# A change to a kernel

A Trainium2 kernel in raw Bass. Each change is traced through the code before it is run; then its result is given, and at the end why.

## The inputs

From the reference program:

~~~python
kernel_name = 'mk_vit_tower_cls_d1_tok_img256_r4_5b6f8b'
~~~

The reference program's inputs, by name, type and shape:

~~~text
x: float32 [64, 1, 112, 112]
cls_tok: float32 [1, 1, 64]
L0_tok_W: float32 [7, 64]
L0_tok_b: float32 [64]
L0_attn_qkv_w: float32 [192, 64]
L0_attn_qkv_b: float32 [192]
L0_attn_proj_w: float32 [64, 64]
L0_attn_proj_b: float32 [64]
L0_attn_logit_scale: float32 [8]
L0_attn_mlp1_w: float32 [96, 2]
L0_attn_mlp1_b: float32 [96]
L0_attn_mlp2_w: float32 [8, 96]
L0_attn_mlp2_b: float32 [8]
L0_ffn_Wq_pk: float32 [64, 512]
L0_ffn_pk_keys: float32 [2, 64, 8, 32]
L0_ffn_Wq: float32 [64, 512]
L0_ffn_keys_table: float32 [32768, 64]
L0_ffn_values_table: float32 [32768, 64]
L0_ffn_Wo: float32 [512, 64]
~~~

## The kernel

This version passes the check below. Parts that the changes do not touch are left out, as marked.

~~~python
from contextlib import ExitStack
import numpy as np
import concourse.bass as bass
from concourse import mybir
F32 = mybir.dt.float32
F32R = mybir.dt.float32r
ALU = mybir.AluOpType
ACT = mybir.ActivationFunctionType
AX = mybir.AxisListType
B, IMG, C = 64, 112, 64
GRID = 8
L = GRID * GRID + 1
H, HD = 8, 8
META = 96
NK, DK, TOPK = 64, 32, 16
NB = 8
T = NB * L
ITERS = B // NB
HALF = T // 2
TT, NT = T // 5, 5
CH = NK * NK // 128
UNITS = CH
R0 = 4
R1 = 3
NCAND = R0 * TOPK + (TOPK - R0) * R1
LOWEST = -3.0e38
MASKED = -1.0e30
EXP_CAP = 80.0
ROUNDING = 2.0 ** -20
EPS = 1e-5
SCALE2 = float(C) ** -0.5
def shape_constants():
# ... lines 33 to 46 left out
    filters = np.concatenate([r2 @ lo2 @ lo1, r2 @ hi2 @ lo1, r1 @ lo1, r1 @ hi1])
# ... lines 48 to 66 left out
def build(nc, d):
    with ExitStack() as ctx:
        def sb(name, shape, dt=F32):
            return ctx.enter_context(nc.sbuf_tensor(name, shape, dt))
        body_sems = []
        def bsem(name):
            s = ctx.enter_context(nc.semaphore(name))
            body_sems.append(s)
            return s
        image_in = bsem("image_in")
        rows_mm, rows_out = bsem("rows_mm"), bsem("rows_out")
        maps_mm, maps_out = bsem("maps_mm"), bsem("maps_out")
        tok_mm, cls_set, h1_ready = bsem("tok_mm"), bsem("cls_set"), bsem("h1_ready")
        cen_mm, sq_ready, var_mm, std_ready, ln_ready = (
            bsem("cen_mm"), bsem("sq_ready"), bsem("var_mm"), bsem("std_ready"), bsem("ln_ready"))
        qk_mm, qk_out, qk_sq, nrm_mm, nrm_ready, qk_unit = (
            bsem("qk_mm"), bsem("qk_out"), bsem("qk_sq"), bsem("nrm_mm"), bsem("nrm_ready"), bsem("qk_unit"))
        v_mm, v_out, kx_ready = bsem("v_mm"), bsem("v_out"), bsem("kx_ready")
        s_mm, s_sub, s_exp, pt_mm, pt_out = (
            bsem("s_mm"), bsem("s_sub"), bsem("s_exp"), bsem("pt_mm"), bsem("pt_out"))
        o_mm, o_out, ot_mm, ot_out, proj_mm, h2_ready = (
            bsem("o_mm"), bsem("o_out"), bsem("ot_mm"), bsem("ot_out"), bsem("proj_mm"), bsem("h2_ready"))
        dve_link = bsem("dve_link")
# ... lines 90 to 95 stand in the diff
            bsem("q2_mm"), bsem("q2_out"), bsem("s2_mm"), bsem("s2_sub"), bsem("s2_exp"),
            bsem("p2_ready"), bsem("pt2_mm"), bsem("pt2_out"))
        v2_mm, v2_out, o2_mm, o2_out, ffn_mm, ffn_added = (
            bsem("v2_mm"), bsem("v2_out"), bsem("o2_mm"), bsem("o2_out"), bsem("ffn_mm"), bsem("ffn_added"))
        y_mm, y_out, y_stored = bsem("y_mm"), bsem("y_out"), bsem("y_stored")
        def sem(name):
            return ctx.enter_context(nc.semaphore(name))
        consts_in, spread_in = sem("consts_in"), sem("spread_in")
# ... lines 104 to 106 left out
        iter_end, iter_clear = sem("iter_end"), sem("iter_clear")
        table = sb("table", [128, H, CH, 128])
        spread = sb("spread", [128, CH * 128], F32R)
# ... lines 110 to 116 stand in the diff
        head_mask = sb("head_mask", [C, H])
        w_qk, b_qk = sb("w_qk", [C, 128]), sb("b_qk", [128, 1])
        w_v, b_v = sb("w_v", [C, C]), sb("b_v", [L, C])
        w_proj, b_proj = sb("w_proj", [C, C]), sb("b_proj", [C, 1])
        q_scale = sb("q_scale", [C, 1])
        rel, mlp1, mlp2 = sb("rel", [3, 2 * L - 1]), sb("mlp1", [3, META]), sb("mlp2", [META + 1, H])
        hid = sb("hid", [META + 1, 2 * L - 1])
        pos_bias = sb("pos_bias", [L, H, L])
        causal = sb("causal", [L, L])
        pk_q, pk_k = (table[0:DK, H - 2, 0:8, :].rearrange("p c n -> p (c n)").rearrange("p (g n) -> p g n", g=16),
                      table[0:DK, H - 2, 8:16, :].rearrange("p c n -> p (c n)").rearrange("p (g n) -> p g n", g=16))
        w_sim = sb("w_sim", [C, H, 2 * NK])
# ... lines 129 to 154 stand in the diff
            return ps[0:parts, k:k + 2, 0:n]
        def halves(ap):
            return ap.rearrange("p (s t) -> p s t", s=2)
        def both(eng_mm, bank, parts, lhsT, rhs, sem_):
            for s in range(2):
                mm = eng_mm(ps[0:parts, bank + s, 0:HALF], lhsT, rhs[:, s * HALF:(s + 1) * HALF],
                            start=True, stop=True)
            mm.then_inc(sem_, 1)
        x_v = d["x"].rearrange("b c y x -> y (b c) x")
        out_v = d["out"].rearrange("(i j) n c -> i (j n) c", j=NB).rearrange("i (t p) c -> i p t c", p=TT)
        consts = [(ident, "ident"), (filters, "filters"), (tok_b, "tok_b"), (cls_tok, "cls_tok"),
                  (center, "center"), (mean, "mean"), (head_sum, "head_sum"), (head_mask, "head_mask"),
                  (w_qk, "w_qk"), (b_qk, "b_qk"), (w_v, "w_v"), (b_v, "b_v"), (w_proj, "w_proj"),
# ... lines 168 to 179 stand in the diff
            sp.dma_start(spread_f, d["spread"]).then_inc(spread_in, 16)
            for h in range(H - 2):
                sp.dma_start(table[:, h, :, :].rearrange("p c n -> p (c n)"), d["table"][:, h, :])\
                  .then_inc(tables_in[h], 16)
            sp.wait_ge(consts_in, 16 * N_CONSTS)
            sp.wait_ge(spread_in, 16)
            sp.wait_ge(set_mm, 2)
            sp.wait_ge(set_dve, 2)
# ... lines 188 to 190 left out
            with sp.Fori(0, ITERS) as it:
                sp.dma_start(image, x_v[:, bass.ds(it * NB, NB), :]).then_inc(image_in, 16)
                sp.wait_ge(y_out, 1)
                sp.dma_start(out_v[bass.ds(it, 1), :, :, :].rearrange("i p t c -> (i p) t c"),
                             y_sb.rearrange("p (t c) -> p t c", t=NT)).then_inc(y_stored, 16)
                sp.wait_ge(y_stored, 16)
                sp.drain().then_inc(iter_end, 1)
                sp.wait_ge(iter_clear, it + 1)
                sp.nop(nofuse=True)
        @block.gpsimd
        def _(pool):
# ... lines 202 to 215 stand in the diff
                    pool.sem_clear(s)
                pool.nop().then_inc(iter_clear, 1)
        @block.tensor
        def _(pe):
            mm = nc.tensor.matmul
            tr = nc.tensor.transpose
            pe.wait_ge(consts_in, 16 * N_CONSTS)
            mm(ps[0:META, 0, 0:2 * L - 1], mlp1[:, :], rel[:, :], start=True, stop=True).then_inc(set_mm, 1)
            for g in range(2 * H):
                last = mm(ps[0:C, 2 + g // 8, (g % 8) * NK:(g % 8 + 1) * NK], pk_q[:, g, :], pk_k[:, g, :],
                          start=True, stop=True)
            last.then_inc(set_mm, 1)
            pe.wait_ge(set_act, 1)
            pe.wait_ge(set_dve, 1)
            for m in range(L):
                last = mm(ps[0:L, 4 + m // NK, (m % NK) * H:(m % NK + 1) * H], hid[:, L - 1 - m:2 * L - 1 - m],
                          mlp2[:, :], start=True, stop=True)
            last.then_inc(set_mm, 1)
            pe.wait_ge(set_act, 4)
            with pe.Fori(0, ITERS) as it:
                pe.wait_ge(image_in, 16)
                for b in range(NB):
# ... lines 238 to 250 stand in the diff
                        pe.wait_ge(h1_ready, 1)
                        pe.wait_ge(cls_set, 1)
                    else:
                        pe.wait_ge(h2_ready, 1)
                    both(mm, 0, C, center[:, :], h_sb[:, :], cen_mm)
                    pe.wait_ge(sq_ready, n + 1)
                    both(mm, 2, C, mean[:, :], s2[0:C, :], var_mm)
                layernorm(0)
                pe.wait_ge(ln_ready, 1)
                both(mm, 4, 128, w_qk[:, :], xh[:, :], qk_mm)
                for b in range(NB):
                    last = mm(ps[0:L, 0, b * C:(b + 1) * C], xh[:, b * L:(b + 1) * L], w_v[:, :],
                              start=True, stop=True)
                last.then_inc(v_mm, 1)
                pe.wait_ge(qk_sq, 1)
                both(mm, 6, 128, head_sum[:, :], s2[:, :], nrm_mm)
                def a1_scores(b):
                    pe.wait_ge(kx_ready, b + 1)
# ... lines 269 to 275 stand in the diff
                                  kx[:, b % 2, 4 * s:4 * s + 4, :].rearrange("p h m -> p (h m)"), start=True, stop=True)
                    last.then_inc(s_mm, 1)
                def a1_turn(b):
# ... lines 279 to 281 left out
                    e = expo[0:L, b % 2, :].rearrange("p (h m) -> p h m", h=H)
                    for h in range(H):
                        last = tr(ps[0:L, 4 + h // 4, (h % 4) * L:(h % 4 + 1) * L], e[:, h, :], ident[0:L, 0:L])
                    last.then_inc(pt_mm, 1)
                def a1_values(b):
# ... lines 287 to 290 left out
                    for h in range(H):
                        last = mm(ps[0:L, 6, h * HD:(h + 1) * HD], pt[:, h, :], v2[:, b, h * HD:(h + 1) * HD],
                                  start=True, stop=True)
                    last.then_inc(o_mm, 1)
                def a1_back(b):
# ... lines 296 to 298 left out
                    tr(ps[0:C, 7, 0:L], s2[0:L, (b % 2) * C:(b % 2 + 1) * C], ident[0:L, 0:L]).then_inc(ot_mm, 1)
# ... lines 300 to 310 left out
                both(mm, 0, C, w_proj[:, :], o2[0:C, :], proj_mm)
                layernorm(1)
                pe.wait_ge(ln_ready, 2)
                def scores(h, t):
# ... lines 315 to 331 stand in the diff
                    s, cp = u // (CH // 2), u % (CH // 2)
                    if u == 0:
                        pe.wait_ge(st_ready, NT * (h + 1))
                    if g >= 2:
                        pe.wait_ge(w_ready, g - 1)
                    for k in range(2):
                        w = spread[:, (2 * cp + k) * 128:(2 * cp + k + 1) * 128]
                        o = ps[0:128, 2 * (g % 2) + k, 0:HALF]
                        mm(o, w, st_hi[:, h % 2, s * HALF:(s + 1) * HALF], start=True, stop=False)
                        last = mm(o, w, st_lo[:, h % 2, s * HALF:(s + 1) * HALF], start=False, stop=True)
                    last.then_inc(a_ready, 1)
                def add_rows(g):
                    h, u = g // UNITS, g % UNITS
                    cp = u % (CH // 2)
                    pe.wait_ge(w_ready, g + 1)
                    pe.wait_ge(tables_in[h], 16)
                    if cp == 0 and g > 0:
# ... lines 349 to 355 stand in the diff
                    if u == 0:
                        if h > 0:
                            pe.wait_ge(ffn_added, h)
                        both(mm, 6, C, w_q2[:, h * C:(h + 1) * C], xh[:, :], q2_mm)
                    if u == 2:
                        pe.wait_ge(q2_out, h + 1)
                        pe.wait_ge(kv_ready, 2 * h + 2)
                        for b in range(NB):
# ... lines 364 to 388 stand in the diff
                    for u in range(UNITS):
                        g = hh * UNITS + u
                        if 0 <= g + 1 < H * UNITS:
# ... lines 392 to 401 stand in the diff
                for t in range(NT):
                    last = tr(ps[0:TT, 6, t * C:(t + 1) * C], h_sb[:, t * TT:(t + 1) * TT], ident[0:C, 0:C])
                last.then_inc(y_mm, 1)
# ... lines 405 to 407 left out
        def _(act):
            A = nc.scalar.activation
            act.wait_ge(set_mm, 1)
            A(hid[0:META, :], ps[0:META, 0, 0:2 * L - 1], ACT.Relu).then_inc(set_act, 1)
            act.wait_ge(set_mm, 2)
            A(w_sim[:, :, :].rearrange("p h n -> p (h n)"),
              ps[0:C, 2:4, :].rearrange("p a n -> p (a n)"), ACT.Copy).then_inc(set_act, 1)
            act.wait_ge(set_mm, 3)
            A(pos_bias[:, :, 0:NK], ps[0:L, 4, :].rearrange("p (m h) -> p h m", h=H), ACT.Copy)\
                .then_inc(set_act, 1)
            A(pos_bias[:, :, NK:L], ps[0:L, 5, 0:H].rearrange("p (m h) -> p h m", h=H), ACT.Copy)\
                .then_inc(set_act, 1)
            act.wait_ge(set_dve, 3)
            A(q_scale[:, :], q_scale[:, :], ACT.Exp).then_inc(set_act, 1)
            with act.Fori(0, ITERS) as it:
# ... lines 423 to 429 stand in the diff
                tok = ps[0:C, 6, :].rearrange("p (j b i) -> p j b i", j=GRID, b=NB)
                for j in range(GRID):
                    last = A(h_tok[:, j, :, :], tok[:, j, :, :], ACT.Identity, bias=tok_b[:, 0:1])
                last.then_inc(h1_ready, 1)
                def layernorm(n):
                    act.wait_ge(cen_mm, n + 1)
                    A(halves(s2[0:C, :]), pair(0, C), ACT.Square).then_inc(sq_ready, 1)
                    act.wait_ge(eps_set, 1)
                    act.wait_ge(var_mm, n + 1)
                    A(halves(pt2[0:C, :]), pair(2, C), ACT.Sqrt, bias=eps[0:C, 0:1]).then_inc(std_ready, 1)
                layernorm(0)
                act.wait_ge(qk_mm, 1)
                A(halves(q2[:, :]), pair(4, 128), ACT.Identity, bias=b_qk[:, 0:1]).then_inc(qk_out, 1)
                act.wait_ge(qk_out, 1)
                A(s2[:, :], q2[:, :], ACT.Square).then_inc(qk_sq, 1)
                act.wait_ge(nrm_mm, 1)
# ... lines 446 to 452 stand in the diff
                    if b >= 2:
                        act.wait_ge(o_mm, b - 1)
                    A(halves(kv[0:L, b % 2, :]), pair(4, L), ACT.Copy).then_inc(pt_out, 1)
                def a1_back(b):
                    act.wait_ge(ot_mm, b + 1)
                    A(o2[0:C, b * L:(b + 1) * L], ps[0:C, 7, 0:L], ACT.Copy).then_inc(ot_out, 1)
# ... lines 459 to 464 left out
                        a1_back(slot - 3)
                layernorm(1)
# ... lines 467 to 480 stand in the diff
                    if h >= 2 and t == 0:
                        act.wait_ge(kv_ready, 2 * h - 2)
                    A(rz_row[:, h % 2, t * TT:(t + 1) * TT], ps[0:128, 5, 256:256 + TT], ACT.Copy)
                    A(st_hi[:, h % 2, t * TT:(t + 1) * TT], ps[0:128, 5, 128:128 + TT], ACT.Copy)\
# ... lines 485 to 519 stand in the diff
                act.wait_ge(pt2_mm, H)
                A(y_sb, ps[0:TT, 6, 0:NT * C], ACT.Copy).then_inc(y_out, 1)
# ... lines 522 to 524 left out
        def _(dve):
            V = nc.vector
# ... lines 527 to 529 left out
            dve.wait_ge(consts_in, 16 * N_CONSTS)
# ... lines 531 to 533 left out
            with dve.Fori(0, ITERS) as it:
                links = [0]
                def link(ins):
                    ins.then_inc(dve_link, 1)
                    links[0] += 1
                    dve.wait_ge(dve_link, links[0])
                V.tensor_copy(h_sb[:, :].rearrange("p (b n) -> p b n", b=NB)[:, :, 0:1],
                              cls_tok[:, 0:1].unsqueeze(1).to_broadcast([C, NB, 1])).then_inc(cls_set, 1)
# ... lines 542 to 548 left out
                V.tensor_tensor(v2[:, :, :], ps[0:L, 0, :].rearrange("p (b c) -> p b c", b=NB),
                                b_v[:, :].unsqueeze(1).to_broadcast([L, NB, C]), ALU.add).then_inc(v_out, 1)
                dve.wait_ge(nrm_ready, 1)
                link(V.tensor_scalar(pt2[:, :], pt2[:, :], 1e-12, None, ALU.max))
                link(V.reciprocal(o2[:, :], pt2[:, :]))
                V.scalar_tensor_tensor(out=qn, in0=q2[0:C, :], scalar=q_scale[:, 0:1], in1=o2[0:C, :],
                                       op0=ALU.mult, op1=ALU.mult).then_inc(qk_unit, 1)
                V.tensor_tensor(kn, q2[C:128, :], o2[C:128, :], ALU.mult).then_inc(qk_unit, 1)
                def a1_shift(b):
                    dve.wait_ge(s_mm, b + 1)
                    if b >= 2:
                        dve.wait_ge(pt_mm, b - 1)
# ... lines 561 to 571 stand in the diff
                    link(V.tensor_reduce(red[:, b % 2, H:2 * H], e, AX.X, ALU.add))
                    link(V.reciprocal(red[:, b % 2, H:2 * H], red[:, b % 2, H:2 * H]))
                def a1_scale(b):
# ... lines 575 to 577 left out
                    V.tensor_tensor(s2[0:L, (b % 2) * C:(b % 2 + 1) * C].rearrange("p (h d) -> p h d", h=H),
# ... lines 579 to 581 left out
                for slot in range(NB + 4):
                    if 2 <= slot <= NB + 1:
                        a1_scale(slot - 2)
                    if slot < NB:
                        a1_shift(slot)
                    if 1 <= slot <= NB:
                        a1_sum(slot - 1)
                dve.wait_ge(proj_mm, 1)
# ... lines 590 to 632 stand in the diff
                    V.tensor_tensor(st_lo[:, h % 2, t * TT:(t + 1) * TT], ps[0:128, 5, 128:128 + TT],
                                    st_hi[:, h % 2, t * TT:(t + 1) * TT].bitcast(F32), ALU.subtract)\
# ... lines 635 to 644 stand in the diff
                    dve.wait_ge(out_done, (CH // 2) * (k + 1))
                    V.tensor_tensor(kv[:, h % 2, s * HALF:(s + 1) * HALF], ps[0:128, 4, 0:HALF],
                                    rz_row[:, h % 2, s * HALF:(s + 1) * HALF], ALU.mult).then_inc(kv_ready, 1)
                def attend(h, u):
                    s = s2[0:L, :].rearrange("p (b m) -> p b m", b=NB)
                    if u == 3:
                        dve.wait_ge(s2_mm, h + 1)
                        for k in range(2):
                            last = V.tensor_tensor(
                                s[:, 4 * k:4 * k + 4, :], ps[0:L, 6 + k, 0:HALF].rearrange("p (b m) -> p b m", b=4),
# ... lines 655 to 672 stand in the diff
                for hh in range(-1, H + 1):
                    for u in range(UNITS):
                        g = hh * UNITS + u
                        if 0 <= hh < H:
                            mask_unit(g)
# ... lines 678 to 695 stand in the diff
                dve.wait_ge(iter_clear, it + 1)
def kernel(x, cls_tok, L0_tok_W, L0_tok_b, L0_attn_qkv_w, L0_attn_qkv_b, L0_attn_proj_w, L0_attn_proj_b,
           L0_attn_logit_scale, L0_attn_mlp1_w, L0_attn_mlp1_b, L0_attn_mlp2_w, L0_attn_mlp2_b,
           L0_ffn_Wq_pk, L0_ffn_pk_keys, L0_ffn_Wq, L0_ffn_keys_table, L0_ffn_values_table, L0_ffn_Wo):
    import concourse.bacc as bacc
    from concourse.bass_utils import run_bass_kernel_spmd as run
# ... lines 702 to 716 stand in the diff
        "w_proj": a["L0_attn_proj_w"].T, "b_proj": col(a["L0_attn_proj_b"]),
        "q_scale": col(np.repeat(a["L0_attn_logit_scale"], HD)),
        "mlp1": np.concatenate([a["L0_attn_mlp1_w"].T, a["L0_attn_mlp1_b"][None]]),
        "mlp2": np.concatenate([a["L0_attn_mlp2_w"].T, a["L0_attn_mlp2_b"][None]]),
        "w_q2": a["L0_ffn_Wq"],
        "w_o2": a["L0_ffn_Wo"].reshape(H, C, C).transpose(1, 0, 2).reshape(C, H * C),
        "pk_q": a["L0_ffn_Wq_pk"].reshape(C, 2, H, DK).transpose(3, 2, 1, 0).reshape(DK, 2 * H, C),
        "pk_k": a["L0_ffn_pk_keys"].transpose(3, 2, 0, 1).reshape(DK, 2 * H, NK),
# ... lines 725 to 736 left out
~~~

## The check

Each version is built for the chip and then run in the instruction-level simulator with its race detector on. The run must end, and the outputs must be finite and agree with the reference within bounds. A version can fail by a data race, a semaphore race, a deadlock, NaN or inf, wrong values, a read of memory that it has not written, or a refusal by the build. The simulator fills memory that was never written with NaN and refuses most reads of bytes that still belong to an earlier tile.

## Change 1, to the kernel above

~~~diff
--- before.py
+++ after.py
@@ -90,6 +90,10 @@
         sc_mm, sc_out, shift_ready, z_ready, rz_ready, st_mm, hi_ready, st_ready = (
             bsem("sc_mm"), bsem("sc_out"), bsem("shift_ready"), bsem("z_ready"), bsem("rz_ready"),
             bsem("st_mm"), bsem("hi_ready"), bsem("st_ready"))
+        pool_link, best_ready, cand_ready, top_ready = (
+            bsem("pool_link"), bsem("best_ready"), bsem("cand_ready"), bsem("top_ready"))
+        sc_shifted = bsem("sc_shifted")
+        s_add, s_red, s2_red, s2_sum = bsem("s_add"), bsem("s_red"), bsem("s2_red"), bsem("s2_sum")
         a_ready, e_ready, w_ready, out_done, kv_ready = (
             bsem("a_ready"), bsem("e_ready"), bsem("w_ready"), bsem("out_done"), bsem("kv_ready"))
         q2_mm, q2_out, s2_mm, s2_sub, s2_exp, p2_ready, pt2_mm, pt2_out = (
@@ -110,7 +114,7 @@
         spread_f = table[:, H - 1, :, :].rearrange("p c n -> p (c n)")
         ident = sb("ident", [128, 128])
         filters = sb("filters", [IMG, 32])
-        w_tok = sb("w_tok", [32, GRID, 4, C])
+        w_tok = sb("w_tok", [128, GRID, C])
         tok_b, cls_tok = sb("tok_b", [C, 1]), sb("cls_tok", [C, 1])
         center, mean = sb("center", [C, C]), sb("mean", [C, C])
         head_sum = sb("head_sum", [128, 128])
@@ -129,26 +133,26 @@
         w_q2, w_o2 = sb("w_q2", [C, H * C]), sb("w_o2", [C, H, C])
         eps = sb("eps", [128, 1])
         h_sb, xh = sb("h_sb", [C, T]), sb("xh", [C, T])
+        wts = sb("wts", [128, 3, T])
         expo = sb("expo", [128, 2, T])
-        wts = sb("wts", [128, 2, T])
         kv = sb("kv", [128, 2, T])
         rz_row = sb("rz_row", [128, 2, T])
         st_hi, st_lo = sb("st_hi", [128, 2, T], F32R), sb("st_lo", [128, 2, T], F32R)
         q2, s2, pt2, o2 = sb("q2", [128, T]), sb("s2", [128, T]), sb("pt2", [128, T]), sb("o2", [128, T])
         v2 = sb("v2", [L, NB, C])
-        sc = sb("sc", [TT, 2, 2 * NK])
-        best = sb("best", [TT, 2, TOPK])
-        rest = sb("rest", [TT, NCAND])
-        cand = sb("cand", [TT, NCAND])
-        top = sb("top", [TT, 2, 24])
-        stat = sb("stat", [TT, 2, 4])
+        sc = sb("sc", [TT, 4, 2 * NK])
+        best = sb("best", [TT, 2, 2, TOPK])
+        rest = sb("rest", [TT, 2, NK])
+        cand, cand_rest = sb("cand", [TT, NCAND]), sb("cand_rest", [TT, NCAND])
+        top = sb("top", [TT, 4, 24])
+        stat = sb("stat", [TT, 4, 4])
         cand_e = sb("cand_e", [TT, TOPK])
         red = sb("red", [L, 2, 16])
         image = kv[0:IMG, :, :].rearrange("p a t -> p (a t)")[:, 0:NB * IMG].rearrange("p (b x) -> p b x", b=NB)
         rows = expo[0:IMG, 0, 0:NB * 32]
-        maps = expo[0:32, 1, 0:NB * 32]
+        maps = expo[:, 1, 0:NB * GRID]
         qn, kn = rz_row[0:C, 0, :], rz_row[0:C, 1, :]
-        kx = wts[0:C, :, :].rearrange("p a (h m) -> p a h m", h=H)
+        kx = wts[0:C, 0:2, :].rearrange("p a (h m) -> p a h m", h=H)
         y_sb = s2[0:TT, 0:NT * C]
         ps = ctx.enter_context(nc.psum_tensor("ps", [128, 8, 512], F32))
         def pair(k, parts, n=HALF):
@@ -168,12 +172,15 @@
                   (b_proj, "b_proj"), (q_scale, "q_scale"), (rel, "rel"), (mlp1, "mlp1"), (mlp2, "mlp2"),
                   (causal, "causal"), (w_q2, "w_q2")]
         N_CONSTS = len(consts) + 4
+        def tile_at(u, step):
+            t = (u - step) // 4
+            return t if (u - step) % 4 == 0 and 0 <= t < NT else None
         block = ctx.enter_context(nc.Block())
         @block.sync
         def _(sp):
             for tile, name in consts:
                 sp.dma_start(tile[:, :], d[name]).then_inc(consts_in, 16)
-            sp.dma_start(w_tok[:, :, :, :].rearrange("p j r c -> p (j r c)"), d["w_tok"]).then_inc(consts_in, 16)
+            sp.dma_start(w_tok[:, :, :].rearrange("p j c -> p (j c)"), d["w_tok"]).then_inc(consts_in, 16)
             sp.dma_start(w_o2[:, :, :].rearrange("p h c -> p (h c)"), d["w_o2"]).then_inc(consts_in, 16)
             sp.dma_start(pk_q, d["pk_q"]).then_inc(consts_in, 16)
             sp.dma_start(pk_k, d["pk_k"]).then_inc(consts_in, 16)
@@ -202,14 +209,73 @@
             nc.gpsimd.memset(eps[:, :], EPS).then_inc(eps_set, 1)
             pool.wait_ge(consts_in, 16 * N_CONSTS)
             with pool.Fori(0, ITERS) as it:
-                for b in range(NB):
+                links = [0]
+                def link(ins):
+                    ins.then_inc(pool_link, 1)
+                    links[0] += 1
+                    pool.wait_ge(pool_link, links[0])
+                P = nc.gpsimd
+                def spread_keys(b):
                     pool.wait_ge(qk_unit, 2)
                     if b >= 2:
                         pool.wait_ge(s_mm, b - 1)
-                    nc.gpsimd.tensor_tensor(
-                        kx[:, b % 2, :, :],
-                        kn[:, b * L:(b + 1) * L].unsqueeze(1).to_broadcast([C, H, L]),
-                        head_mask[:, :].unsqueeze(2).to_broadcast([C, H, L]), ALU.mult).then_inc(kx_ready, 1)
+                    P.tensor_tensor(kx[:, b % 2, :, :],
+                                    kn[:, b * L:(b + 1) * L].unsqueeze(1).to_broadcast([C, H, L]),
+                                    head_mask[:, :].unsqueeze(2).to_broadcast([C, H, L]), ALU.mult)\
+                        .then_inc(kx_ready, 1)
+                def a1_shift(b):
+                    pool.wait_ge(s_red, b + 1)
+                    e = expo[0:L, b % 2, :].rearrange("p (h m) -> p h m", h=H)
+                    P.tensor_tensor(e, e, red[:, b % 2, 0:H].unsqueeze(2).to_broadcast([L, H, L]), ALU.subtract)\
+                        .then_inc(s_sub, 1)
+                for b in range(NB + 1):
+                    if b < NB:
+                        spread_keys(b)
+                    if b >= 1:
+                        a1_shift(b - 1)
+                def candidates(h, t):
+                    n = NT * h + t
+                    pool.wait_ge(best_ready, 6 * (n + 1))
+                    if n >= 1:
+                        pool.wait_ge(top_ready, 5 * (n - 1) + 2)
+                    b0, b1 = best[:, n % 2, 0, :], best[:, n % 2, 1, :]
+                    P.tensor_tensor(cand[:, 0:R0 * TOPK].rearrange("p (a b) -> p a b", a=R0),
+                                    b0[:, 0:R0].unsqueeze(2).to_broadcast([TT, R0, TOPK]),
+                                    b1.unsqueeze(1).to_broadcast([TT, R0, TOPK]), ALU.add)
+                    P.tensor_tensor(cand[:, R0 * TOPK:NCAND].rearrange("p (a b) -> p a b", b=R1),
+                                    b0[:, R0:TOPK].unsqueeze(2).to_broadcast([TT, TOPK - R0, R1]),
+                                    b1[:, 0:R1].unsqueeze(1).to_broadcast([TT, TOPK - R0, R1]), ALU.add)\
+                        .then_inc(cand_ready, 1)
+                def threshold(h, t):
+                    n = NT * h + t
+                    tp, st = top[:, n % 4, :], stat[:, n % 4, :]
+                    pool.wait_ge(top_ready, 5 * (n + 1))
+                    P.tensor_scalar(st[:, 1:2], tp[:, 15:16], tp[:, 16:17], -0.5, ALU.add, ALU.mult)
+                    link(P.tensor_scalar(st[:, 0:1], st[:, 0:1], ROUNDING, tp[:, 15:16], ALU.mult, ALU.subtract))
+                    link(P.tensor_scalar(st[:, 0:1], st[:, 0:1], st[:, 1:2], tp[:, 0:1], ALU.min, ALU.add))
+                    P.tensor_scalar(st[:, 1:2], st[:, 0:1], EXP_CAP, tp[:, 0:1], ALU.min, ALU.subtract)\
+                        .then_inc(shift_ready, 1)
+                    pool.wait_ge(shift_ready, n + 1)
+                    P.tensor_scalar(sc[:, n % 4, 0:NK], sc[:, n % 4, 0:NK], st[:, 1:2], None, ALU.add)\
+                        .then_inc(sc_shifted, 1)
+                def attend(h, u):
+                    s = s2[0:L, :].rearrange("p (b m) -> p b m", b=NB)
+                    if u == 5:
+                        pool.wait_ge(s2_red, h + 1)
+                        P.tensor_tensor(s, s, red[:, 0, 0:NB].unsqueeze(2).to_broadcast([L, NB, L]), ALU.subtract)\
+                            .then_inc(s2_sub, 1)
+                    if u == 10:
+                        pool.wait_ge(s2_sum, h + 1)
+                        P.tensor_tensor(s, s, red[:, 0, NB:2 * NB].unsqueeze(2).to_broadcast([L, NB, L]), ALU.mult)\
+                            .then_inc(p2_ready, 1)
+                for hh in range(-1, H + 1):
+                    for u in range(UNITS):
+                        if hh + 1 < H and tile_at(u, 4) is not None:
+                            candidates(hh + 1, tile_at(u, 4))
+                        if hh + 1 < H and tile_at(u, 10) is not None:
+                            threshold(hh + 1, tile_at(u, 10))
+                        if hh >= 1:
+                            attend(hh - 1, u)
                 pool.wait_ge(iter_end, it * 4 + 4)
                 pool.nop(nofuse=True)
                 for s in body_sems:
@@ -238,13 +304,14 @@
                     last = mm(ps[0:IMG, 6, b * 32:(b + 1) * 32], image[:, b, :], filters[:, :], start=True, stop=True)
                 last.then_inc(rows_mm, 1)
                 pe.wait_ge(rows_out, 1)
-                mm(ps[0:32, 7, 0:NB * 32], filters[:, :], rows, start=True, stop=True).then_inc(maps_mm, 1)
+                rows_v = rows.rearrange("p (b r i) -> p b r i", b=NB, r=4)
+                for r in range(4):
+                    last = mm(ps[32 * r:32 * r + 32, 7, 0:NB * GRID], filters[:, :], rows_v[:, :, r, :],
+                              start=True, stop=True)
+                last.then_inc(maps_mm, 1)
                 pe.wait_ge(maps_out, 1)
-                maps_v = maps.rearrange("p (b r i) -> p b r i", b=NB, r=4)
                 for j in range(GRID):
-                    for r in range(4):
-                        last = mm(ps[0:C, 6, j * 64:(j + 1) * 64], w_tok[:, j, r, :], maps_v[:, :, r, :],
-                                  start=(r == 0), stop=(r == 3))
+                    last = mm(ps[0:C, 6, j * 64:(j + 1) * 64], w_tok[:, j, :], maps, start=True, stop=True)
                 last.then_inc(tok_mm, 1)
                 def layernorm(n):
                     if n == 0:
@@ -269,7 +336,7 @@
                     if b == 0:
                         pe.wait_ge(v_out, 1)
                     if b >= 2:
-                        pe.wait_ge(s_sub, 2 * b - 3)
+                        pe.wait_ge(s_add, b - 1)
                     bank = 2 * (b % 2)
                     for s in range(2):
                         last = mm(ps[0:L, bank + s, 0:HALF], qn[:, b * L:(b + 1) * L],
@@ -315,17 +382,17 @@
                     n = NT * h + t
                     if n >= 1:
                         pe.wait_ge(sc_out, n)
-                    if n >= 2:
-                        pe.wait_ge(st_ready, n - 1)
+                        pe.wait_ge(st_ready, NT * h + max(0, t - 3))
                     mm(ps[0:TT, 5, 0:128], xh[:, t * TT:(t + 1) * TT], w_sim[:, h, :],
                        start=True, stop=True).then_inc(sc_mm, 1)
                 def turn_scores(h, t):
                     n = NT * h + t
+                    pe.wait_ge(sc_shifted, n + 1)
                     pe.wait_ge(rz_ready, n + 1)
-                    if t < NT - 1:
-                        pe.wait_ge(sc_out, n + 2)
-                    tr(ps[0:128, 5, 128:128 + TT], sc[:, n % 2, :], ident[0:TT, 0:TT])
-                    mm(ps[0:128, 5, 256:256 + TT], stat[:, n % 2, 3:4].to_broadcast([TT, 128]), ident[0:TT, 0:TT],
+                    pe.wait_ge(sc_out, NT * h + min(t + 4, NT))
+                    pe.wait_ge(st_ready, n)
+                    tr(ps[0:128, 5, 128:128 + TT], sc[:, n % 4, :], ident[0:TT, 0:TT])
+                    mm(ps[0:128, 5, 256:256 + TT], stat[:, n % 4, 3:4].to_broadcast([TT, 128]), ident[0:TT, 0:TT],
                        start=True, stop=True).then_inc(st_mm, 1)
                 def spread_scores(g):
                     h, u = g // UNITS, g % UNITS
@@ -349,7 +416,7 @@
                         pe.wait_ge(kv_ready, g // (CH // 2))
                     for k in range(2):
                         last = mm(ps[0:128, 4, 0:HALF], table[:, h, 2 * cp + k, :],
-                                  wts[:, g % 2, k * HALF:(k + 1) * HALF],
+                                  wts[:, g % 3, k * HALF:(k + 1) * HALF],
                                   start=(cp == 0 and k == 0), stop=(cp == CH // 2 - 1 and k == 1))
                     last.then_inc(out_done, 1)
                 def attend(h, u):
@@ -364,25 +431,25 @@
                             last = mm(ps[0:L, 6 + b // 4, (b % 4) * L:(b % 4 + 1) * L], q2[0:C, b * L:(b + 1) * L],
                                       kv[0:C, h % 2, b * L:(b + 1) * L], start=True, stop=True)
                         last.then_inc(s2_mm, 1)
-                    if u == 10:
+                    if u == 12:
                         pe.wait_ge(p2_ready, h + 1)
                         for b in range(NB):
                             last = tr(ps[0:L, 6 + b // 4, (b % 4) * L:(b % 4 + 1) * L],
                                       s2[0:L, b * L:(b + 1) * L], ident[0:L, 0:L])
                         last.then_inc(pt2_mm, 1)
-                    if u == 12:
+                    if u == 14:
                         pe.wait_ge(pt2_out, h + 1)
                         for b in range(NB):
                             last = tr(ps[0:L, 6, b * C:(b + 1) * C], kv[C:128, h % 2, b * L:(b + 1) * L],
                                       ident[C:128, C:128])
                         last.then_inc(v2_mm, 1)
-                    if u == 14:
+                    if u == 16:
                         pe.wait_ge(v2_out, h + 1)
                         for b in range(NB):
                             last = mm(ps[0:C, 6 + b // 4, (b % 4) * L:(b % 4 + 1) * L], v2[:, b, :],
                                       pt2[0:L, b * L:(b + 1) * L], start=True, stop=True)
                         last.then_inc(o2_mm, 1)
-                    if u == 16:
+                    if u == 18:
                         pe.wait_ge(o2_out, h + 1)
                         both(mm, 6, C, w_o2[:, h, :], o2[0:C, :], ffn_mm)
                 for hh in range(-1, H + 1):
@@ -392,10 +459,10 @@
                             spread_scores(g + 1)
                         if 0 <= g - 1 < H * UNITS:
                             add_rows(g - 1)
-                        if hh + 1 < H and u % 5 == 0 and u // 5 < NT:
-                            scores(hh + 1, u // 5)
-                        if hh + 1 < H and u >= 6 and (u - 6) % 5 == 0 and (u - 6) // 5 < NT:
-                            turn_scores(hh + 1, (u - 6) // 5)
+                        if hh + 1 < H and tile_at(u, 0) is not None:
+                            scores(hh + 1, tile_at(u, 0))
+                        if hh + 1 < H and tile_at(u, 12) is not None:
+                            turn_scores(hh + 1, tile_at(u, 12))
                         if hh >= 1:
                             attend(hh - 1, u)
                 pe.wait_ge(ffn_added, H)
@@ -423,7 +490,7 @@
                 act.wait_ge(rows_mm, 1)
                 A(rows, ps[0:IMG, 6, 0:NB * 32], ACT.Copy).then_inc(rows_out, 1)
                 act.wait_ge(maps_mm, 1)
-                A(maps, ps[0:32, 7, 0:NB * 32], ACT.Copy).then_inc(maps_out, 1)
+                A(maps, ps[0:128, 7, 0:NB * GRID], ACT.Copy).then_inc(maps_out, 1)
                 act.wait_ge(tok_mm, 1)
                 h_tok = h_sb[:, :].rearrange("p (b n) -> p b n", b=NB)[:, :, 1:L]\
                     .rearrange("p b (i j) -> p j b i", j=GRID)
@@ -446,7 +513,7 @@
                 act.wait_ge(ln_ready, 1)
                 A(halves(pt2[:, :]), pair(6, 128), ACT.Sqrt).then_inc(nrm_ready, 1)
                 def a1_exp(b):
-                    act.wait_ge(s_sub, 2 * b + 2)
+                    act.wait_ge(s_sub, b + 1)
                     A(expo[0:L, b % 2, :], expo[0:L, b % 2, :], ACT.Exp).then_inc(s_exp, 1)
                 def a1_turned(b):
                     act.wait_ge(pt_mm, b + 1)
@@ -467,14 +534,14 @@
                 def scores(h, t):
                     n = NT * h + t
                     act.wait_ge(sc_mm, n + 1)
-                    if n >= 2:
-                        act.wait_ge(st_mm, n - 1)
-                    A(sc[:, n % 2, :], ps[0:TT, 5, 0:128], ACT.Copy).then_inc(sc_out, 1)
+                    if n >= 4:
+                        act.wait_ge(st_mm, n - 3)
+                    A(sc[:, n % 4, :], ps[0:TT, 5, 0:128], ACT.Copy).then_inc(sc_out, 1)
                 def partition_sum(h, t):
                     n = NT * h + t
                     act.wait_ge(shift_ready, n + 1)
-                    A(cand_e[:, :], top[:, n % 2, 0:TOPK], ACT.Exp, bias=stat[:, n % 2, 1:2],
-                      accum_out=stat[:, n % 2, 2:3]).then_inc(z_ready, 1)
+                    A(cand_e[:, :], top[:, n % 4, 0:TOPK], ACT.Exp, bias=stat[:, n % 4, 1:2],
+                      accum_out=stat[:, n % 4, 2:3]).then_inc(z_ready, 1)
                 def turned_scores(h, t):
                     n = NT * h + t
                     act.wait_ge(st_mm, n + 1)
@@ -485,35 +552,35 @@
                         .then_inc(hi_ready, 1)
                 def exp_unit(g):
                     act.wait_ge(a_ready, g + 1)
-                    if g >= 2:
-                        act.wait_ge(w_ready, g - 1)
-                    A(halves(expo[:, g % 2, :]), pair(2 * (g % 2), 128), ACT.Exp).then_inc(e_ready, 1)
+                    if g >= 3:
+                        act.wait_ge(out_done, g - 2)
+                    A(halves(wts[:, g % 3, :]), pair(2 * (g % 2), 128), ACT.Exp).then_inc(e_ready, 1)
                 def attend(h, u):
                     if u == 0:
                         act.wait_ge(q2_mm, h + 1)
                         A(halves(q2[0:C, :]), pair(6, C), ACT.Copy, scale=SCALE2).then_inc(q2_out, 1)
-                    if u == 6:
+                    if u == 7:
                         act.wait_ge(s2_sub, h + 1)
                         A(s2[0:L, :], s2[0:L, :], ACT.Exp).then_inc(s2_exp, 1)
-                    if u == 10:
+                    if u == 12:
                         act.wait_ge(pt2_mm, h + 1)
                         A(halves(pt2[0:L, :]), pair(6, L), ACT.Copy).then_inc(pt2_out, 1)
-                    if u == 12:
+                    if u == 14:
                         act.wait_ge(v2_mm, h + 1)
                         A(v2[:, :, :].rearrange("p b c -> p (b c)"), ps[0:L, 6, :], ACT.Copy).then_inc(v2_out, 1)
-                    if u == 14:
+                    if u == 16:
                         act.wait_ge(o2_mm, h + 1)
                         A(halves(o2[0:C, :]), pair(6, C), ACT.Copy).then_inc(o2_out, 1)
                 for hh in range(-1, H + 1):
                     for u in range(UNITS):
                         if 0 <= hh < H:
                             exp_unit(hh * UNITS + u)
-                        if hh + 1 < H and u % 5 == 0 and u // 5 < NT:
-                            scores(hh + 1, u // 5)
-                        if hh + 1 < H and u >= 5 and (u - 5) % 5 == 0 and (u - 5) // 5 < NT:
-                            partition_sum(hh + 1, (u - 5) // 5)
-                        if hh + 1 < H and u >= 6 and (u - 6) % 5 == 0 and (u - 6) // 5 < NT:
-                            turned_scores(hh + 1, (u - 6) // 5)
+                        if hh + 1 < H and tile_at(u, 0) is not None:
+                            scores(hh + 1, tile_at(u, 0))
+                        if hh + 1 < H and tile_at(u, 11) is not None:
+                            partition_sum(hh + 1, tile_at(u, 11))
+                        if hh + 1 < H and tile_at(u, 12) is not None:
+                            turned_scores(hh + 1, tile_at(u, 12))
                         if hh >= 1:
                             attend(hh - 1, u)
                 act.wait_ge(y_mm, 1)
@@ -561,11 +628,9 @@
                     e = expo[0:L, b % 2, :].rearrange("p (h m) -> p h m", h=H)
                     V.tensor_tensor(halves(expo[0:L, b % 2, :]), pair(2 * (b % 2), L),
                                     halves(pos_bias[:, :, :].rearrange("p h m -> p (h m)")), ALU.add)\
-                        .then_inc(s_sub, 1)
-                    dve.wait_ge(s_sub, 2 * b + 1)
-                    link(V.tensor_reduce(red[:, b % 2, 0:H], e, AX.X, ALU.max))
-                    V.tensor_tensor(e, e, red[:, b % 2, 0:H].unsqueeze(2).to_broadcast([L, H, L]), ALU.subtract)\
-                        .then_inc(s_sub, 1)
+                        .then_inc(s_add, 1)
+                    dve.wait_ge(s_add, b + 1)
+                    V.tensor_reduce(red[:, b % 2, 0:H], e, AX.X, ALU.max).then_inc(s_red, 1)
                 def a1_sum(b):
                     dve.wait_ge(s_exp, b + 1)
                     e = expo[0:L, b % 2, :].rearrange("p (h m) -> p h m", h=H)
@@ -590,43 +655,44 @@
                 V.scalar_tensor_tensor(out=halves(h_sb[:, :]), in0=pair(0, C), scalar=b_proj[:, 0:1],
                                        in1=halves(h_sb[:, :]), op0=ALU.add, op1=ALU.add).then_inc(h2_ready, 1)
                 layernorm(1)
-                def best16(h, t, side):
-                    n = NT * h + t
-                    dve.wait_ge(sc_out, n + 1)
-                    s = sc[:, n % 2, side * NK:(side + 1) * NK]
-                    link(V.max(best[:, side, 0:8], s))
-                    link(V.match_replace(rest[:, 0:NK], best[:, side, 0:8], s, LOWEST))
-                    link(V.max(best[:, side, 8:16], rest[:, 0:NK]))
-                def candidates(h, t):
-                    n = NT * h + t
-                    V.tensor_tensor(cand[:, 0:R0 * TOPK].rearrange("p (a b) -> p a b", a=R0),
-                                    best[:, 0, 0:R0].unsqueeze(2).to_broadcast([TT, R0, TOPK]),
-                                    best[:, 1, :].unsqueeze(1).to_broadcast([TT, R0, TOPK]), ALU.add)
-                    link(V.tensor_tensor(cand[:, R0 * TOPK:NCAND].rearrange("p (a b) -> p a b", b=R1),
-                                         best[:, 0, R0:TOPK].unsqueeze(2).to_broadcast([TT, TOPK - R0, R1]),
-                                         best[:, 1, 0:R1].unsqueeze(1).to_broadcast([TT, TOPK - R0, R1]), ALU.add))
-                    link(V.max(top[:, n % 2, 0:8], cand[:, :]))
-                    link(V.match_replace(rest[:, :], top[:, n % 2, 0:8], cand[:, :], LOWEST))
-                def threshold(h, t):
-                    n = NT * h + t
-                    tp, st = top[:, n % 2, :], stat[:, n % 2, :]
-                    link(V.max(tp[:, 8:16], rest[:, :]))
-                    link(V.match_replace(rest[:, :], tp[:, 8:16], rest[:, :], LOWEST))
-                    link(V.max(tp[:, 16:24], rest[:, :]))
-                    link(V.tensor_scalar(st[:, 0:1], tp[:, 15:16], tp[:, 16:17], -0.5, ALU.add, ALU.mult))
-                    link(V.tensor_reduce(st[:, 1:2], best[:, :, :].rearrange("p s k -> p (s k)"), AX.X, ALU.max,
-                                         apply_absolute_value=True))
-                    link(V.scalar_tensor_tensor(out=st[:, 1:2], in0=st[:, 1:2], scalar=ROUNDING, in1=tp[:, 15:16],
-                                                op0=ALU.mult, op1=ALU.subtract))
-                    link(V.tensor_scalar(st[:, 0:1], st[:, 1:2], st[:, 0:1], tp[:, 0:1], ALU.min, ALU.add))
-                    V.tensor_scalar(st[:, 1:2], st[:, 0:1], EXP_CAP, tp[:, 0:1], ALU.min, ALU.subtract)\
-                        .then_inc(shift_ready, 1)
-                    dve.wait_ge(shift_ready, n + 1)
-                    V.tensor_scalar(sc[:, n % 2, 0:NK], sc[:, n % 2, 0:NK], st[:, 1:2], None, ALU.add)
+                def best16(h, t, step):
+                    n = NT * h + t
+                    if step == 1:
+                        dve.wait_ge(sc_out, n + 1)
+                        if n >= 2:
+                            dve.wait_ge(cand_ready, n - 1)
+                    else:
+                        dve.wait_ge(best_ready, 6 * n + 2 * (step - 1))
+                    for side in range(2):
+                        s = sc[:, n % 4, side * NK:(side + 1) * NK]
+                        top8 = best[:, n % 2, side, 0:8]
+                        if step == 1:
+                            V.max(top8, s).then_inc(best_ready, 1)
+                        if step == 2:
+                            V.match_replace(rest[:, side, :], top8, s, LOWEST).then_inc(best_ready, 1)
+                        if step == 3:
+                            V.max(best[:, n % 2, side, 8:16], rest[:, side, :]).then_inc(best_ready, 1)
+                def top24(h, t, step):
+                    n = NT * h + t
+                    if step == 0:
+                        dve.wait_ge(cand_ready, n + 1)
+                        if n >= 4:
+                            dve.wait_ge(st_mm, n - 3)
+                        V.tensor_reduce(stat[:, n % 4, 0:1], best[:, n % 2, :, :].rearrange("p s k -> p (s k)"),
+                                        AX.X, ALU.max, apply_absolute_value=True)
+                    else:
+                        dve.wait_ge(top_ready, 5 * n + step)
+                    k = step // 2
+                    src = cand[:, :] if step < 2 else cand_rest[:, :]
+                    if step % 2 == 0:
+                        V.max(top[:, n % 4, 8 * k:8 * k + 8], src).then_inc(top_ready, 1)
+                    else:
+                        V.match_replace(cand_rest[:, :], top[:, n % 4, 8 * k:8 * k + 8], src, LOWEST)\
+                            .then_inc(top_ready, 1)
                 def invert_sum(h, t):
                     n = NT * h + t
                     dve.wait_ge(z_ready, n + 1)
-                    V.reciprocal(stat[:, n % 2, 3:4], stat[:, n % 2, 2:3]).then_inc(rz_ready, 1)
+                    V.reciprocal(stat[:, n % 4, 3:4], stat[:, n % 4, 2:3]).then_inc(rz_ready, 1)
                 def low_part(h, t):
                     n = NT * h + t
                     dve.wait_ge(hi_ready, n + 1)
@@ -635,10 +701,8 @@
                         .then_inc(st_ready, 1)
                 def mask_unit(g):
                     dve.wait_ge(e_ready, g + 1)
-                    if g >= 2:
-                        dve.wait_ge(out_done, g - 1)
-                    V.scalar_tensor_tensor(out=halves(wts[:, g % 2, :]), in0=pair(2 * (g % 2), 128), scalar=0.0,
-                                           in1=halves(expo[:, g % 2, :]), op0=ALU.is_ge, op1=ALU.mult)\
+                    V.scalar_tensor_tensor(out=halves(wts[:, g % 3, :]), in0=pair(2 * (g % 2), 128), scalar=0.0,
+                                           in1=halves(wts[:, g % 3, :]), op0=ALU.is_ge, op1=ALU.mult)\
                         .then_inc(w_ready, 1)
                 def take_sum(k):
                     h, s = k // 2, k % 2
@@ -655,18 +719,13 @@
                                 causal[:, :].unsqueeze(1).to_broadcast([L, 4, L]), ALU.add)
                         link(last)
                     if u == 4:
-                        link(V.tensor_reduce(red[:, 0, 0:NB], s, AX.X, ALU.max))
-                    if u == 5:
-                        V.tensor_tensor(s, s, red[:, 0, 0:NB].unsqueeze(2).to_broadcast([L, NB, L]), ALU.subtract)\
-                            .then_inc(s2_sub, 1)
-                    if u == 7:
+                        V.tensor_reduce(red[:, 0, 0:NB], s, AX.X, ALU.max).then_inc(s2_red, 1)
+                    if u == 8:
                         dve.wait_ge(s2_exp, h + 1)
                         link(V.tensor_reduce(red[:, 0, NB:2 * NB], s, AX.X, ALU.add))
-                        link(V.reciprocal(red[:, 0, NB:2 * NB], red[:, 0, NB:2 * NB]))
-                    if u == 8:
-                        V.tensor_tensor(s, s, red[:, 0, NB:2 * NB].unsqueeze(2).to_broadcast([L, NB, L]), ALU.mult)\
-                            .then_inc(p2_ready, 1)
-                    if u == 17:
+                    if u == 9:
+                        V.reciprocal(red[:, 0, NB:2 * NB], red[:, 0, NB:2 * NB]).then_inc(s2_sum, 1)
+                    if u == 19:
                         dve.wait_ge(ffn_mm, h + 1)
                         V.tensor_tensor(halves(h_sb[:, :]), pair(6, C), halves(h_sb[:, :]), ALU.add)\
                             .then_inc(ffn_added, 1)
@@ -678,18 +737,16 @@
                         if g >= CH // 2 and g % (CH // 2) == 0 and g // (CH // 2) <= 2 * H:
                             take_sum(g // (CH // 2) - 1)
                         if hh + 1 < H:
-                            if u >= 7 and (u - 7) % 5 == 0 and (u - 7) // 5 < NT:
-                                low_part(hh + 1, (u - 7) // 5)
-                            if u >= 5 and (u - 5) % 5 == 0 and (u - 5) // 5 < NT:
-                                invert_sum(hh + 1, (u - 5) // 5)
-                            if u < 5 * NT:
-                                t, step = u // 5, u % 5
-                                if step in (1, 2):
-                                    best16(hh + 1, t, step - 1)
-                                if step == 3:
-                                    candidates(hh + 1, t)
-                                if step == 4:
-                                    threshold(hh + 1, t)
+                            if tile_at(u, 13) is not None:
+                                low_part(hh + 1, tile_at(u, 13))
+                            if tile_at(u, 11) is not None:
+                                invert_sum(hh + 1, tile_at(u, 11))
+                            for step in reversed(range(5)):
+                                if tile_at(u, 5 + step) is not None:
+                                    top24(hh + 1, tile_at(u, 5 + step), step)
+                            for step in (1, 2, 3):
+                                if tile_at(u, step) is not None:
+                                    best16(hh + 1, tile_at(u, step), step)
                         if hh >= 1:
                             attend(hh - 1, u)
                 dve.drain().then_inc(iter_end, 1)
@@ -702,15 +759,15 @@
     a = {k: np.asarray(v) for k, v in locals().items() if k not in ("bacc", "run")}
     f = {k: v.astype(np.float32) for k, v in shape_constants().items()}
     col = lambda v: v.reshape(-1, 1)
-    w_tok = np.zeros((4, GRID, GRID, 4, C), np.float32)
+    w_tok = np.zeros((4, 4, GRID, GRID, C), np.float32)
     for m, (row, column) in enumerate([(0, 0), (1, 0), (0, 1), (1, 1), (3, 2), (2, 3), (3, 3)]):
         for j in range(GRID):
-            w_tok[column, j, j, row] = a["L0_tok_W"][m]
+            w_tok[row, column, j, j] = a["L0_tok_W"][m]
     qkv_w, qkv_b = a["L0_attn_qkv_w"], a["L0_attn_qkv_b"]
     rows = np.concatenate([a["L0_ffn_keys_table"], a["L0_ffn_values_table"]], axis=1)
     f.update({
         "x": a["x"],
-        "w_tok": w_tok.reshape(32, -1),
+        "w_tok": w_tok.reshape(128, -1),
         "tok_b": col(a["L0_tok_b"]), "cls_tok": col(a["cls_tok"]),
         "w_qk": qkv_w[0:2 * C].T, "b_qk": col(qkv_b[0:2 * C]),
         "w_v": qkv_w[2 * C:].T, "b_v": np.broadcast_to(qkv_b[2 * C:], (L, C)),
~~~

### Trace

1. Inventory of the hunks, in order.
- New body semaphores: `pool_link, best_ready, cand_ready, top_ready, sc_shifted, s_add, s_red, s2_red, s2_sum`.
- `w_tok` becomes [128,8,64]. `wts` gets 3 slots, `sc/top/stat` 4, `best` 2. `rest` is split by side, `cand_rest` is new, and `maps` is [128,64].
- `tile_at(u, step)` spaces tiles 4 units apart.
- Pool gains the softmax shifts, candidates, threshold, and attend 5 and 10.
- PE: the maps are stacked over 4 partition groups in bank 7; bank 5 waits are new; `wts` is taken g%3; attend moves to 12..18.
- ACT: exp goes straight into `wts`; waits and slots are new.
- DVE: `best16` and `top24` are staged, and the mask is in place.
- Host: `w_tok` is laid out by row first.

2. Space per partition. `w_tok` goes 8192 → 2048 (-6144). Additions: `wts` +2080, `sc` +1024, `best` +128, `rest` 400 → 512 (+112), `cand_rest` +400, `top` +192, `stat` +32. The net is -2176 bytes, so usage shrinks.

3. Token maps. Does the stacked layout carry the same sums? `rows_v[:, :, r, :]` is [112,8,8], 64 columns, and lands at `ps[32*r:32*r+32, 7, 0:64]`. Starts are 0/32/64/96, legal column tiles with M=32. The Trainium skill's PSUM page lets different column tiles use one bank, and `start=True` clears only the quadrant written. Partition 32r+8·column+j' matches `w_tok[row, column, j, j]` reshaped to 128 rows. One K=128 product equals the old four. ACT reads all 128 partitions after `maps_mm`; all four quadrants are written. The free order (b i) matches `tok`.

4. First attention. b=0: Pool makes kx(0), then kx(1), then waits `s_red` 1. PE needs kx(0) only, DVE adds and reduces, so `s_red` reaches 1. b=2: `spread_keys(2)` waits `s_mm` 1, already available. b=7 is followed by a trip with only `a1_shift(7)`, waiting `s_red` 8. PE `s_add >= b - 1` covers DVE's read of b-2's banks. Could DVE overwrite `red[:, b%2]` while Pool reads it for b-2? DVE waits `s_mm` b+1, which needs `kx_ready` b+1, and Pool issues `spread_keys(b)` after `a1_shift(b-2)`. Each Q7 core handles its own partitions in order, so the later completion covers the earlier one. `s_sub` now has only Pool increments; ACT waits b+1. DVE's `a1_sum(b)` needs Pool's shift of b, which waits `s_red` b+1 from DVE's earlier `a1_shift(b)`; that one waits `s_mm` b+1 and, from b=2, `pt_mm` b-1: no cycle.

5. `best16`. Six increments per tile. n=0: step 2 waits 2, step 3 waits 4. n=1: 8 and 10. n=39: 236 and 238. Steps sit at 1, 2, 3 + 4t, so tiles do not interleave. Reuse of `best[n%2]` waits `cand_ready` n-1, which is candidates(n-2). The DVE reduction of n-2 is issued four units before and on the same queue, and its `top_ready` increments are waited on by later steps before this write.

6. `top24`. Do tiles overlap in `top_ready`? Step 4 of t is at 9+4t, step 0 of t+1 also at 9+4t; `reversed(range(5))` issues step 4 first. Waits are 5n+1..5n+4; Pool's threshold waits 5(n+1). n=39 ends at 200. `cand` is read by steps 0 and 1 only, and candidates(n) waits 5(n-1)+2. `cand_rest` is written at step 1 after a wait of 5n+1, beyond step 4 of n-1.

7. Threshold arithmetic. `st1 = -(tp15+tp16)/2`; `st0 = absmax*ROUNDING - tp15`; `st0 = min(st0, st1)+tp0`: the old value with columns exchanged. The unlinked first write of st1 precedes the linked one on the same Pool partitions, and completion of the second covers it. The unmarked `tensor_reduce` into `stat[...,0:1]` precedes V.max on DVE's strict FIFO. The later `top_ready` 5(n+1) therefore covers it. The sc shift waits `shift_ready`. All operands are SBUF, so GpSimd may use them.

8. Four-slot reuse. ACT's `scores(n)` waits `st_mm` n-3, the transpose of n-4. That transpose waited `sc_shifted` and `rz_ready`, so Pool, ACT and DVE are done with the slot's old `sc`, `top` and `stat`. DVE's step 0 carries the same wait. PE reads column 3 and this too ends at `st_mm`.

9. Bank 5. u=0: scores(0). u=12: scores(3), then turn(0), which waits `sc_out` 4, so ACT's read of scores(3) has finished. scores(4) at u=16 waits `st_ready` 1, then turn(1) waits `sc_out` 5 and `st_ready` 1. turn(4) is at 28 and low_part(4) at 29. Next head's scores(0) waits `st_ready` 5(h), all earlier tiles. Each PE write therefore follows the previous ACT and DVE reads.

10. Progress. Units run candidates 4+4t, top24 5..9+4t, threshold 10+4t, partition and invert 11+4t, turn 12+4t, low 13+4t; the last is 29 of 32. Within unit 12, ACT issues scores(3) before turned(0), matching PE. `spread_scores` for the next head at u=31 needs all five `st_ready`, reached at 29. Every dependence goes to an earlier unit or an earlier item of the same unit.

11. `wts` ring. `exp_unit(3)` writes slot 0 after `out_done` 1, which is add_rows(0); g=255 waits 253, add_rows(252). Was the removed `w_ready` wait needed for PSUM? Exp(g) waits `a_ready` g+1, and PE's spread(g) waited `w_ready` g-1, so mask(g-2) had left those banks. Mask(g) waits `e_ready` g+1 and works exactly in place. PE unit g-2 runs add_rows(g-3) without needing exp(g). The aliased `kx` slots were last read by PE before spread(0).

12. Second attention. Pool at 5 waits `s2_red` h+1 from DVE 4; ACT exp is at 7, DVE sums at 8 (linked) and inverts at 9, Pool scales at 10, PE turns at 12. Next head's `red` writes: the maximum at u=4 follows `s2_exp` of the previous head. The sum at u=8 waits `s2_exp` h+1, hence Pool's `s2_sub`, issued after its u=10 scale. PE 14, 16, 18 keep the chain through `pt2_out`, `v2_out` and `o2_out`; DVE adds at 19.

13. Iteration end. All new semaphores go through `bsem`, so they are cleared after four `iter_end` increments. Pool's own increments (`kx_ready` 8, `s_sub` 8, `cand_ready` 40, `shift_ready` 40, `sc_shifted` 40, `s2_sub` 8, `p2_ready` 8) are each awaited by DVE, PE or ACT before their drains, and `pool_link` by Pool itself. The order lines of PE's `a1_` slots are left out and appear unchanged.

14. Weighing: no fault was met. The riskiest new access is ACT's exp into `wts[:, g % 3, :]`, closed by `act.wait_ge(out_done, g - 2)`; next is shared bank 5, closed by the `sc_out` and `st_ready` waits in `turn_scores`. The remaining doubt is a builder rule on Pool operands or column-offset outputs. The forecast is a pass.

Verdict before the run: it passes the check (chance of passing: 86 in 100).

### Result

The version passed the check.

## Why change 1 passed

A near version failed with a data race:

~~~text
RaceCondition: Single-core race (core 0)
READ(top) without proper synchronization with prior op WRITE(top) which is DVE instruction #74, but this READ is only synchronized with DVE instructions through #73.
Prior Instruction I-5633 : DVE Max wait:S[top_ready]>=4 out=[dt.float32@top_set+16:[[96, 104], [1, 8]]] in=[dt.float32@cand_rest_set:[[100, 104], [1, 100]]]  update:S[top_ready]++1
[cut]
~~~

From that version to this one:

~~~diff
--- before.py
+++ after.py
@@ -742,5 +742,5 @@
                             if tile_at(u, 11) is not None:
                                 invert_sum(hh + 1, tile_at(u, 11))
-                            for step in range(5):
+                            for step in reversed(range(5)):
                                 if tile_at(u, 5 + step) is not None:
                                     top24(hh + 1, tile_at(u, 5 + step), step)
~~~

The new `top_ready` is a plain count shared by all tiles, so Pool's `pool.wait_ge(top_ready, 5 * (n + 1))` is sound only if the fifth increment of tile n comes from its own step 4. Steps sit at `tile_at(u, 5 + step)`: step 4 of tile t and step 0 of tile t+1 both fall in unit 9+4t. `reversed(range(5))` issues step 4 first, so count 5(n+1) means all five steps of tile n.

In the near version, `range(5)` issued step 0 of tile 1 first. It waits only on `cand_ready`, then raises `top_ready` from 4 to 5. Step 4 of tile 0 makes it 6. The message names that step: a Max with `wait:S[top_ready]>=4`, reading `cand_rest` and writing `top` at offset 16, columns 16 to 23 of slot 0. The reader is synchronised only through DVE #73, likely step 0 of tile 1, while the write is #74. The message does not name the reader. It is likely Pool's `threshold`, whose first instruction reads `tp[:, 16:17]` after waiting for 5.

The rule, that a shared count of single increments, short of the total, proves a particular write only if increment order fixes which instructions supply it, follows from the code; the message confirms the failing order.

The trace in hindsight. The forecast was right. Step 6 decided it: it placed step 4 of t and step 0 of t+1 in the same unit, 9+4t, and named `reversed(range(5))` as what keeps the count of 5(n+1) tied to tile n. The recount agrees: waits 5n+1 to 5n+4 and a total of 200 for 40 tiles. Step 13 mentioned left-out PE order lines, but the verdict did not rest on them. The pass settles the doubt about builder rules on Pool operands and column-offset outputs, as far as the build goes. It settles nothing about a run on the chip, which is not run.

To carry over. When a staged pipeline shares one counting semaphore across tiles, list every unit in which stages of two tiles meet and check that issue order gives the older tile's last increment before the newer tile's first.
